# A change to a kernel

A Trainium2 kernel in Tile for eight cores. Each change is traced through the code before it is run; then its result is given, and at the end why.

## The inputs

From the reference program:

~~~python
kernel_name = 'mk_sandwich_d1_jaxref_r8_98fb61'
~~~

The reference program's inputs, by name, type and shape, before any split over the cores:

~~~text
L0_attn_x: bfloat16 [1, 2048, 128]
L0_attn_W_hg: bfloat16 [256, 128]
L0_attn_W_out: bfloat16 [128, 128]
L0_ffn_wqkv: bfloat16 [2, 128, 1536]
L0_ffn_q_scale: bfloat16 [2, 64]
L0_ffn_k_scale: bfloat16 [2, 64]
L0_ffn_wo: bfloat16 [2, 512, 128]
L0_ffn_ln_g: bfloat16 [2, 128]
L0_ffn_ln_b: bfloat16 [2, 128]
L0_ffn_w1: bfloat16 [2, 128, 682]
L0_ffn_b1: bfloat16 [2, 682]
L0_ffn_w2: bfloat16 [2, 341, 128]
L0_ffn_b2: bfloat16 [2, 128]
~~~

## The kernel

This version passes the check below.

~~~python
import numpy as np
import ml_dtypes
import concourse.bass as bass
from concourse import mybir
BF = mybir.dt.bfloat16
F32 = mybir.dt.float32
ACT = mybir.ActivationFunctionType
ALU = mybir.AluOpType
AX = mybir.AxisListType
GROUPS = [list(range(8))]
T = 384
OFF = 100
Q0 = 64
W = T - Q0
def input_shard_spec():
    return {}
def _tables():
    e = np.arange(32) * 2.0
    inv = 1.0 / 10000.0 ** (e / 64.0)
    t = np.arange(T, dtype=np.float64)
    f = inv[:, None] * t[None, :]
    base = (e + 0.4 * 64) / (1.4 * 64)
    sc = base[:, None] ** ((t - T // 2) / 32.0)[None, :]
    planes = (8.0 * np.cos(f) * sc, 8.0 * np.sin(f) * sc, np.cos(f) / sc, np.sin(f) / sc)
    tab = np.stack([np.concatenate([m] * 4, 0) for m in planes], 1)
    return tab.astype(ml_dtypes.bfloat16)
def _masks():
    kk = np.arange(128)[:, None]
    i = np.arange(64)[None, :]
    band = (kk - 64 <= i) & (kk >= i)
    m = np.zeros((2, 128, 2, 64))
    for r in range(2):
        for w in (1, 2):
            ok = band.copy()
            if r == 0:
                qpos, kpos = 64 * w + i, 64 * (w - 1) + kk
                ok &= (kpos >= OFF) | (qpos < OFF)
            m[r, :, w - 1, :] = np.where(ok, 0.0, -30000.0)
    g = np.where(band, 0.0, -30000.0)
    return m, g
def kernel(tc, ins, outs):
    nc = tc.nc
    out = outs[0]
    x = ins["L0_attn_x"]
    V, S, G, PE, SP = nc.vector, nc.scalar, nc.gpsimd, nc.tensor, nc.sync
    tab_d = nc.inline_tensor(_tables(), name="rope_tab")
    mdyn, mgen = _masks()
    cst = np.zeros((128, 776), np.float32)
    cst[:, 0:128] = np.eye(128)
    cst[:, 128:256] = np.eye(128) - 1.0 / 128
    cst[:, 256:448] = np.concatenate([mgen] * 3, 1)
    for h in range(4):
        cst[32 * h : 32 * h + 32, 448 + h] = 1.0
    cst[:, 452] = 1.0 / 128
    cst[:, 456:520] = 1.0
    for h in range(4):
        cst[h, 520 + 32 * h : 520 + 32 * h + 32] = 1.0
        cst[4 + h, 648 + 32 * h : 648 + 32 * h + 32] = 1.0
    cst_d = nc.inline_tensor(cst.astype(ml_dtypes.bfloat16), name="cst")
    per = np.zeros((2, 128, 130), np.float32)
    per[:, :, 0:128] = mdyn.reshape(2, 128, 128)
    per[1, :, 128] = 1.0
    per[0, OFF:, 129] = 1.0
    per[1, :, 129] = 1.0
    per_d = nc.inline_tensor(per.astype(ml_dtypes.bfloat16), name="percore")
    idf_d = nc.inline_tensor(np.eye(128, dtype=np.float32), name="idf")
    with (
        tc.sbuf_pool(name="c", bufs=1) as cp,
        tc.sbuf_pool(name="w", bufs=2) as wp,
        tc.psum_pool(name="px", bufs=1) as pxp,
        tc.psum_pool(name="pb", bufs=2) as pbp,
        tc.psum_pool(name="ps", bufs=3) as psp,
    ):
        def ps(shape, dt=F32):
            return psp.tile(shape, dt, name="ps", tag="ps")
        def big():
            return pbp.tile([128, 2, 512], F32, name="big", tag="big")
        pid = SP.partition_id()
        g0 = nc.s_assert_within(pid * 252 + (1948 - 2048 * ((pid + 7) // 8)), 0, 1948, skip_runtime_bounds_check_because="pid is in 0..7")
        g1 = nc.s_assert_within(pid * 252, 0, 1764, skip_runtime_bounds_check_because="pid is in 0..7")
        first = nc.s_assert_within((pid + 7) // 8, 0, 1, skip_runtime_bounds_check_because="pid is in 0..7")
        xt = cp.tile([128, 3, 128], BF, name="xt")
        SP.dma_start(out=xt[:, 1:3, :], in_=x[0, bass.ds(g1 + 28, 256), :].rearrange("(n p) d -> p n d", p=128))
        SP.dma_start(out=xt[0:OFF, 0, :], in_=x[0, bass.ds(g0, OFF), :])
        SP.dma_start(out=xt[OFF:128, 0, :], in_=x[0, bass.ds(g1, 28), :])
        pc = cp.tile([128, 130], BF, name="pc")
        SP.dma_start(out=pc[:], in_=per_d[bass.ds(first, 1), :, :].rearrange("o p c -> p (o c)"))
        nz = pc[:, 128:129]
        xr = cp.tile([128, 2, 128], BF, name="xr")
        SP.dma_start(out=xr[:], in_=x[0, bass.ds(g1 + 28, 256), :].rearrange("(p n) d -> p n d", n=2))
        cs = cp.tile([128, 776], BF, name="cs")
        whg_n = cp.tile([128, 2, 128], BF, name="whg_n")
        raw = cp.tile([2, 128], BF, name="raw")
        rows = cp.tile([2, 4 * 128], BF, name="rows")
        rows2 = cp.tile([2, 2 * 128 + 682], BF, name="rows2")
        wout_n = cp.tile([128, 128], BF, name="wout_n")
        tab = cp.tile([128, 4, T], BF, name="tab")
        wqkv = cp.tile([128, 2, 1536], BF, name="wqkv")
        wo = cp.tile([128, 2, 4, 128], BF, name="wo")
        w1 = cp.tile([128, 2, 682], BF, name="w1")
        w2 = cp.tile([128, 2, 3, 128], BF, name="w2")
        b2r = cp.tile([1, 2, 128], BF, name="b2r")
        idf = cp.tile([128, 128], F32, name="idf")
        S.dma_start(out=cs[:], in_=cst_d[:, :])
        S.dma_start(out=whg_n[:], in_=ins["L0_attn_W_hg"].rearrange("(c p) d -> p c d", p=128))
        S.dma_start(out=raw[:, 0:64], in_=ins["L0_ffn_q_scale"][:, :])
        S.dma_start(out=raw[:, 64:128], in_=ins["L0_ffn_k_scale"][:, :])
        S.dma_start(out=tab[:, 2:4, :], in_=tab_d[:, 2:4, :])
        G.dma_start(out=rows2[:, 0:128], in_=ins["L0_ffn_ln_g"][:, :])
        G.dma_start(out=rows2[:, 128:256], in_=ins["L0_ffn_ln_b"][:, :])
        G.dma_start(out=rows2[:, 256:938], in_=ins["L0_ffn_b1"][:, :])
        SP.dma_start(out=tab[:, 0:2, :], in_=tab_d[:, 0:2, :])
        SP.dma_start(out=wqkv[:, 0, :], in_=ins["L0_ffn_wqkv"][0, :, :])
        SP.dma_start(out=wout_n[:], in_=ins["L0_attn_W_out"][:, :])
        SP.dma_start(out=w1[:], in_=ins["L0_ffn_w1"].rearrange("l p c -> p l c"))
        SP.dma_start(out=wqkv[:, 1, :], in_=ins["L0_ffn_wqkv"][1, :, :])
        for l in range(2):
            SP.dma_start(out=wo[:, l, :, :], in_=ins["L0_ffn_wo"][l, :, :].rearrange("(c p) d -> p c d", p=128))
        for l in range(2):
            SP.dma_start(out=w2[:, l, 0:2, :], in_=ins["L0_ffn_w2"][l, 0:256, :].rearrange("(c p) d -> p c d", p=128))
        SP.dma_start(out=w2[0:85, :, 2, :], in_=ins["L0_ffn_w2"][:, 256:341, :].rearrange("l p d -> p l d"))
        SP.dma_start(out=b2r[:], in_=ins["L0_ffn_b2"][:, :].rearrange("(o l) d -> o l d", o=1))
        SP.dma_start(out=idf[:], in_=idf_d[:, :])
        ident = cs[:, 0:128]
        cmat = cs[:, 128:256]
        sel4 = cs[:, 448:452]
        invn = cs[:, 452:453]
        ones64 = cs[:, 456:520]
        hsq, hsk = cs[0:8, 520:648], cs[0:8, 648:776]
        eps = cp.tile([128, 1], F32, name="eps")
        onesr = cp.tile([1, W], BF, name="onesr")
        hs = cp.tile([128, T], BF, name="hs")
        h2 = cp.tile([128, T], BF, name="h2")
        sq2 = cp.tile([128, T], BF, name="sq2")
        zer = cp.tile([128, T], BF, name="zer")
        sts = cp.tile([128, 8], F32, name="sts")
        nzf = cp.tile([128, 1], F32, name="nzf")
        msk = cp.tile([128, 5, 64], BF, name="msk")
        sqs = {(g, s): cp.tile([128, 2, T], BF, name=f"sq{g}{s}") for g in range(2) for s in range(2)}
        qk = {(g, s): cp.tile([128, 2, T], BF, name=f"qk{g}{s}") for g in range(2) for s in range(2)}
        X = pxp.tile([128, 512], F32, name="X")
        ldall = cp.tile([128, 2, 4, W], F32, name="ldall")
        chk = cp.tile([128, 2, 20], F32, name="chk")
        XA = cp.tile([128, W], F32, name="XA")
        fin = cp.tile([128, 3, 128], BF, name="fin")
        okf = cp.tile([128, 40], BF, name="okf")
        ch2 = cp.tile([128, 40], F32, name="ch2")
        oki = cp.tile([1, 1], mybir.dt.int32, name="oki")
        st = cp.tile([128, 3, 6], F32, name="stf")
        WARM = T + 8
        def warm(k, start=False):
            for _ in range(k):
                PE.matmul(X[:, WARM:512], lhsT=zer[:, 0:128], rhs=zer[:, 0 : 512 - WARM], start=start, stop=True, skip_group_check=True)
        def warm2(t, k):
            for _ in range(k):
                PE.matmul(t[:, 0:256], lhsT=zer[:, 0:128], rhs=zer[:, 0:256], start=True, stop=True, skip_group_check=True)
        SET6 = "natural_log_exp_and_others"
        ENG = mybir.EngineType
        def tcols(n):
            return slice(0, 128) if n == 0 else slice(127 + n, T, 2)
        def accum(cols, lhsT, rhs, start=False, stop=False):
            for p in range(2):
                c = slice(cols.start + p, cols.stop + p, cols.step)
                PE.matmul(X[64 * p : 64 * p + 64, c], lhsT=lhsT[:, 64 * p : 64 * p + 64], rhs=rhs, start=start, stop=stop, skip_group_check=True)
        def ln_exp(dst, src, n, scale=1.0, bias=None):
            t = wp.tile([128, 24], F32, name="lnt")
            if bias is None:
                S.activation(out=t[:, 0:n], in_=src, func=ACT.Ln, scale=scale)
            else:
                S.activation(out=t[:, 0:n], in_=src, func=ACT.Ln, scale=scale, bias=bias)
            S.activation(out=dst, in_=t[:, 0:n], func=ACT.Exp, scale=-0.5)
        def ln_stats(srcs):
            st = wp.tile([128, 3, 6], F32, name="st")
            mv = wp.tile([128, 3, 2], F32, name="mv")
            for n in (1, 2, 0):
                V.bn_stats(out=st[:, n, :], in_=srcs(n))
            for n in (1, 2, 0):
                V.bn_aggr(out=mv[:, n, :], in_=st[:, n, :])
            r = wp.tile([128, 3], F32, name="r")
            ln_exp(r[:], mv[:, :, 1], 3, bias=eps[:])
            return mv, r
        with tc.manual_schedule(engines={ENG.Activation, ENG.DVE, ENG.PE, ENG.Pool}):
            S.preload_act_table_set(SET6)
            V.memset(zer[:], 0.0)
            V.memset(eps[:], 1e-5)
            V.memset(onesr[:], 1.0)
            V.memset(sq2[:, 0:64], 0.0)
            for g in range(2):
                V.memset(sqs[g, 0][:, :, 0:64], 0.0)
            V.memset(sts[:, 0:1], 0.0)
            V.memset(X[:, 0:1], 0.0)
            vpid = V.partition_id()
            every = cp.tile([128, 8, 2], F32, name="every")
            exchange = tc.collective(replica_groups=GROUPS, shared_outs=[every[:]], sems=1)
            cc = exchange.__enter__()
            warm(24, True)
            for s in range(2):
                G.tensor_copy(
                    out=rows[:, 256 * s : 256 * s + 256].rearrange("l (a h e) -> l a h e", a=2, h=4),
                    in_=raw[:, 64 * s : 64 * s + 64].rearrange("l (a e) -> l a e", a=2).unsqueeze(2).to_broadcast([2, 2, 4, 32]),
                )
            whg = cp.tile([128, 2, 128], BF, name="whg")
            pt = ps([128, 2, 128], BF)
            for c in range(2):
                PE.transpose(pt[:, c, :], whg_n[:, c, :], ident)
            V.tensor_copy(out=whg[:], in_=pt[:])
            warm(12, True)
            mv, r = ln_stats(lambda n: xt[:, n, :])
            S.preload_act_table_set("sigmoid_and_others")
            xn = cp.tile([128, 3, 128], BF, name="xn")
            pt = ps([128, T], BF)
            for n in (1, 2, 0):
                V.tensor_scalar(out=xn[:, n, :], in0=xt[:, n, :], scalar1=mv[:, n, 0:1], scalar2=r[:, n : n + 1], op0=ALU.subtract, op1=ALU.mult)
                PE.transpose(pt[:, 128 * n : 128 * n + 128], xn[:, n, :], ident)
            xnT = cp.tile([128, T], BF, name="xnT")
            V.tensor_copy(out=xnT[:], in_=pt[:])
            ph = big()
            PE.matmul(ph[:, 0, 0:T], lhsT=whg[:, 0, :], rhs=xnT[:], start=True, stop=True)
            PE.matmul(ph[:, 1, 0:T], lhsT=whg[:, 1, :], rhs=xnT[:], start=True, stop=True)
            vecf = cp.tile([128, 2, 12], F32, name="vecf")
            pvec = ps([128, 4, 2], BF)
            for j in range(4):
                PE.transpose(pvec[:, j, :], rows[:, 128 * j : 128 * j + 128], ident[0:2, 0:2])
            V.tensor_copy(out=vecf[:, :, 0:4].rearrange("p l j -> p j l"), in_=pvec[:])
            TA = cp.tile([128, 2, 2, 2, 2, T], BF, name="TA")
            def tables(E, l, s):
                E.tensor_scalar(out=TA[:, l, s, 0, :, :], in0=tab[:, 2 * s : 2 * s + 2, :], scalar1=vecf[:, l, 2 * s : 2 * s + 1], scalar2=None, op0=ALU.mult)
                E.tensor_scalar(out=TA[:, l, s, 1, 0, :], in0=tab[:, 2 * s + 1, :], scalar1=vecf[:, l, 2 * s + 1 : 2 * s + 2], scalar2=-1.0, op0=ALU.mult, op1=ALU.mult)
                E.tensor_scalar(out=TA[:, l, s, 1, 1, :], in0=tab[:, 2 * s, :], scalar1=vecf[:, l, 2 * s + 1 : 2 * s + 2], scalar2=None, op0=ALU.mult)
            wsp = cp.tile([128, 2, 2, 2, 2, 128], BF, name="wsp")
            def split_w(l):
                src = wqkv[:, l, 0:1024].rearrange("p (s h a e) -> p s h a e", s=4, h=4, a=2)
                for a in range(2):
                    G.tensor_copy(
                        out=wsp[:, l, :, :, a, :].rearrange("p s g (h e) -> p (s g) h e", h=4),
                        in_=src[:, :, :, a, :],
                    )
            split_w(0)
            sh = cp.tile([128, T], BF, name="sh")
            sg = cp.tile([128, T], BF, name="sg")
            at = cp.tile([128, T], F32, name="at")
            ga = cp.tile([128, T], BF, name="ga")
            gb = cp.tile([128, T], BF, name="gb")
            bt = cp.tile([128, T], BF, name="bt")
            H = cp.tile([128, 253], F32, name="H")
            hl = cp.tile([128, T], BF, name="hl")
            junk = cp.tile([128, 252], F32, name="junk")
            def sig(a, b):
                S.activation(out=sh[:, a:b], in_=ph[:, 0, a:b], func=ACT.Sigmoid)
                S.activation(out=sg[:, a:b], in_=ph[:, 1, a:b], func=ACT.Sigmoid)
                S.activation(out=at[:, a:b], in_=ph[:, 1, a:b], func=ACT.Sigmoid, scale=-1.0)
            def gb_(a, b):
                V.tensor_scalar(out=ga[:, a:b], in0=sh[:, a:b], scalar1=0.5, scalar2=None, op0=ALU.min)
                V.scalar_tensor_tensor(out=gb[:, a:b], in0=ph[:, 0, a:b], scalar=0.0, in1=ga[:, a:b], op0=ALU.max, op1=ALU.add)
                V.tensor_tensor(out=bt[:, a:b], in0=gb[:, a:b], in1=sg[:, a:b], op=ALU.mult)
            sig(0, 252)
            gb_(0, 252)
            V.tensor_tensor(out=at[:, OFF : OFF + 1], in0=at[:, OFF : OFF + 1], in1=nz, op=ALU.mult)
            V.tensor_tensor_scan(out=H[:, 0:252], data0=at[:, 0:252], data1=bt[:, 0:252], initial=0.0, op0=ALU.mult, op1=ALU.add)
            V.tensor_scalar(out=junk[:], in0=at[:, 0:252], scalar1=1.0, scalar2=None, op0=ALU.mult, op1=ALU.mult, accum_out=H[:, 252:253])
            (recv,) = cc.sems
            inc = cc.remote_dma_broadcast_einops(every[:], H[:, 251:253], remote_sem=recv, repeat="R p f -> S p R f")
            cc.wait_inc(recv, inc, acquire=[every[:]])
            exchange.__exit__(None, None, None)
            sig(252, T)
            split_w(1)
            w1c = cp.tile([128, 2, 682], BF, name="w1c")
            w1g = cp.tile([128, 2, 682], BF, name="w1g")
            b1e = cp.tile([128, 2, 6], F32, name="b1e")
            lbb = cp.tile([128, 2], BF, name="lbb")
            def ffn_w(E, l):
                E.tensor_scalar(out=w1g[:, l, :], in0=w1[:, l, :], scalar1=vecf[:, l, 4:5], scalar2=None, op0=ALU.mult)
            def ffn_b(l):
                pb = ps([128, 6])
                for g in range(2):
                    for c in range(3):
                        n = 128 if c < 2 else 85
                        o = 341 * g + 128 * c
                        PE.matmul(pb[0:n, 3 * g + c : 3 * g + c + 1], lhsT=w1[:, l, o : o + n], rhs=lbb[:, l : l + 1], start=True, stop=True)
                for c in range(3):
                    n = 128 if c < 2 else 85
                    V.tensor_tensor(out=b1e[0:n, l, c::3], in0=pb[0:n, c::3], in1=vecf[0:n, l, 6 + c :: 3], op=ALU.add)
            def ffn_c(l):
                for a, b in ((0, 341), (341, 682)):
                    pcm = ps([128, 512])
                    PE.matmul(pcm[:, 0 : b - a], lhsT=cmat, rhs=w1g[:, l, a:b], start=True, stop=True)
                    V.tensor_copy(out=w1c[:, l, a:b], in_=pcm[:, 0 : b - a])
            S.preload_act_table_set(SET6)
            S.copy(out=hl[:, 0:252], in_=H[:, 0:252])
            wout = cp.tile([128, 128], BF, name="wout")
            pt = ps([128, 128])
            PE.matmul(pt[:], lhsT=wout_n[:], rhs=cmat, start=True, stop=True)
            S.copy(out=wout[:], in_=pt[:])
            gb_(252, T)
            V.tensor_tensor_scan(out=hl[:, 252:T], data0=at[:, 252:T], data1=bt[:, 252:T], initial=H[:, 251:252], op0=ALU.mult, op1=ALU.add)
            cpr = cp.tile([128, T], BF, name="cpr")
            V.tensor_tensor_scan(out=cpr[:], data0=at[:], data1=zer[:], initial=1.0, op0=ALU.mult, op1=ALU.add)
            pv = ps([128, 8, 2], BF)
            for j in range(2):
                PE.transpose(pv[:, j, :], rows2[:, 128 * j : 128 * j + 128], ident[0:2, 0:2])
            for g in range(2):
                for c in range(3):
                    n = 128 if c < 2 else 85
                    o = 256 + 341 * g + 128 * c
                    PE.transpose(pv[0:n, 2 + 3 * g + c, :], rows2[:, o : o + n], ident[0:2, 0:2])
            V.tensor_copy(out=vecf[:, :, 4:6].rearrange("p l j -> p j l"), in_=pv[:, 0:2, :])
            V.tensor_copy(out=lbb[:], in_=pv[:, 1, :])
            for c in range(3):
                n = 128 if c < 2 else 85
                V.tensor_copy(out=vecf[0:n, :, 6 + c :: 3][:, :, 0:2].rearrange("p l j -> p j l"), in_=pv[0:n, 2 + c :: 3, :][:, 0:2, :])
            warm(16, True)
            po = ps([128, 3, 128])
            for n in range(3):
                PE.matmul(po[:, n, :], lhsT=hl[:, tcols(n)], rhs=wout[:], start=(n == 0), stop=False, skip_group_check=True)
            V.tensor_tensor_scan(out=sts[:, 1:8], data0=every[:, 0:7, 1], data1=every[:, 0:7, 0], initial=0.0, op0=ALU.mult, op1=ALU.add)
            woutc = cp.tile([128, 128], BF, name="woutc")
            carry = cp.tile([128, 1], F32, name="carry")
            V.tensor_copy(out=carry[:], in_=sts[:, bass.ds(vpid, 1)])
            V.tensor_scalar(out=woutc[:], in0=wout[:], scalar1=carry[:], scalar2=None, op0=ALU.mult)
            for n in range(3):
                PE.matmul(po[:, n, :], lhsT=cpr[:, tcols(n)], rhs=woutc[:], start=False, stop=(n == 2), skip_group_check=True)
            ffn_w(G, 0)
            tables(G, 1, 1)
            tables(V, 0, 1)
            tables(V, 0, 0)
            warm(38, True)
            qb = cp.tile([128, 3], F32, name="qb")
            scr = cp.tile([128, 3, 128], BF, name="scr")
            for n in range(3):
                S.activation(out=scr[:, n, :], in_=po[:, n, :], func=ACT.Square, accum_out=qb[:, n : n + 1])
            rb = cp.tile([128, 3], F32, name="rb")
            ln_exp(rb[:], qb[:], 3, scale=1.0 / 128, bias=eps[:])
            x1 = cp.tile([128, 3, 128], F32, name="x1")
            for n in (1, 2, 0):
                V.scalar_tensor_tensor(out=x1[:, n, :], in0=po[:, n, :], scalar=rb[:, n : n + 1], in1=xt[:, 0, :] if n == 0 else xr[:, n - 1, :], op0=ALU.mult, op1=ALU.add)
            mv, r = ln_stats(lambda n: x1[:, n, :])
            V.tensor_copy(out=nzf[:], in_=nz)
            V.tensor_copy(out=msk[:, 0:2, :], in_=pc[:, 0:128].rearrange("p (w q) -> p w q", q=64))
            V.tensor_copy(out=msk[:, 2:5, :], in_=cs[:, 256:448].rearrange("p (w q) -> p w q", q=64))
            y = cp.tile([128, 3, 128], BF, name="y")
            warm(6, True)
            for i, n in enumerate((1, 2, 0)):
                V.tensor_scalar(out=y[:, n, :], in0=x1[:, n, :], scalar1=mv[:, n, 0:1], scalar2=r[:, n : n + 1], op0=ALU.subtract, op1=ALU.mult)
            def shifted(dst, lo):
                S.copy(out=dst[:, lo:T], in_=X[:, lo:T])
                S.activation(out=dst[64:128, OFF : OFF + 1], in_=X[64:128, OFF : OFF + 1], func=ACT.Copy, scale=nzf[64:128, :])
            def layer(l, exact):
                K0 = 64 * l
                pj, ab, sums, ssp, tps = {}, {}, {}, {}, {}
                def lo_(s):
                    return Q0 if s == 0 else K0
                def proj(g, s):
                    pj[g, s] = big()
                    for a in range(2):
                        PE.matmul(pj[g, s][:, a, lo_(s) : T], lhsT=wsp[:, l, s, g, a, :], rhs=hs[:, lo_(s) : T], start=True, stop=True)
                def evac(g, s):
                    ab[g, s] = wp.tile([128, 2, T], BF, name="ab", bufs=4)
                    if (g, s) == (0, 1):
                        for a in range(2):
                            S.copy(out=ab[g, s][:, a, lo_(s) : T], in_=pj[g, s][:, a, lo_(s) : T])
                    else:
                        S.copy(out=ab[g, s][:, :, lo_(s) : T], in_=pj[g, s][:, :, lo_(s) : T])
                def square(E, g, s):
                    d = sqs[g, s][:, :, lo_(s) : T]
                    if E is S:
                        S.activation(out=d, in_=ab[g, s][:, :, lo_(s) : T], func=ACT.Square)
                    else:
                        E.tensor_tensor(out=d, in0=ab[g, s][:, :, lo_(s) : T], in1=ab[g, s][:, :, lo_(s) : T], op=ALU.mult)
                def ssq(g, s):
                    if s == 1:
                        ssp[g] = ps([128, 3, 8])
                    for n in range(3):
                        for a in range(2):
                            PE.matmul(ssp[g][:, n, 4 * s : 4 * s + 4], lhsT=sqs[g, s][:, a, 128 * n : 128 * n + 128], rhs=sel4, start=(a == 0), stop=(a == 1), skip_group_check=True)
                def prods(g, s, mid=None):
                    lo = lo_(s)
                    tps[g, s] = []
                    for a in range(2):
                        t = wp.tile([128, 2, T], BF, name=f"tp{a}")
                        V.tensor_tensor(out=t[:, :, lo:T], in0=ab[g, s][:, a, lo:T].unsqueeze(1).to_broadcast([128, 2, T - lo]), in1=TA[:, l, s, a, :, lo:T], op=ALU.mult)
                        if a == 0 and mid is not None:
                            mid()
                        tps[g, s].append(t)
                def add(E, g, s):
                    lo = lo_(s)
                    sums[g, s] = wp.tile([128, 2, T], BF, name=f"sm{g}{s}", bufs=1)
                    E.tensor_tensor(out=sums[g, s][:, :, lo:T], in0=tps[g, s][0][:, :, lo:T], in1=tps[g, s][1][:, :, lo:T], op=ALU.add)
                rns, rTs, prts, pbs = {}, {}, {}, {}
                def norm1(g):
                    ss = wp.tile([128, 24], F32, name="ss")
                    V.tensor_scalar(out=ss[:], in0=ssp[g][:].rearrange("p n h -> p (n h)"), scalar1=1e-24, scalar2=None, op0=ALU.max)
                    rns[g] = wp.tile([128, 3, 8], BF, name="rn")
                    ln_exp(rns[g][:].rearrange("p n h -> p (n h)"), ss[:], 24)
                def norm2a(g):
                    prt = ps([8, T], BF)
                    for n in range(3):
                        PE.transpose(prt[:, 128 * n : 128 * n + 128], rns[g][:, n, :], ident)
                    prts[g] = prt
                def norm2b(g):
                    rTs[g] = wp.tile([8, T], BF, name="rT")
                    V.tensor_copy(out=rTs[g][:], in_=prts[g][:])
                def norm3a(g, s):
                    lo = lo_(s)
                    pbs[g, s] = ps([128, T])
                    PE.matmul(pbs[g, s][:, lo:T], lhsT=hsq if s == 0 else hsk, rhs=rTs[g][:, lo:T], start=True, stop=True)
                def norm3b(g, s):
                    lo = lo_(s)
                    V.tensor_tensor(out=qk[g, s][:, :, lo:T], in0=pbs[g, s][:, lo:T].unsqueeze(1).to_broadcast([128, 2, T - lo]), in1=sums[g, s][:, :, lo:T], op=ALU.mult)
                va = wp.tile([128, 3, 512], BF, name="va")
                vb = wp.tile([128, 2, 512], BF, name="vb")
                pvs = {}
                def vproj(ns):
                    pvs[ns] = big()
                    for i, n in enumerate(ns):
                        PE.matmul(pvs[ns][:, i, :], lhsT=hs[:, 128 * n : 128 * n + 128], rhs=wqkv[:, l, 1024:1536], start=True, stop=True)
                def vcopy(ns):
                    S.copy(out=va[:, ns[0] : ns[-1] + 1, :], in_=pvs[ns][:, 0 : len(ns), :])
                pT = wp.tile([128, 8, W], BF, name="pT")
                oT = wp.tile([128, 4, W], BF, name="oT")
                pxs = {}
                def masks(c):
                    pxs[c] = big()
                    for i in range(2):
                        PE.matmul(pxs[c][:, i, 0:W], lhsT=ident, rhs=msk[:].rearrange("p w q -> p (w q)"), start=True, stop=False, skip_group_check=True)
                def rowmax(c):
                    g, j = c // 2, c % 2
                    for i in range(2):
                        p = 64 * j + 32 * i
                        nm = wp.tile([128, 5], BF, name="nm")
                        V.memset(nm[:], 0.0)
                        for ws in ((1, 2, 3, 4), (5,)):
                            pm = ps([64, 4, 128])
                            for k, w in enumerate(ws):
                                PE.matmul(pm[:, k, :], lhsT=msk[:, w - 1, :], rhs=ident, start=(k == 0), stop=False, skip_group_check=True)
                            for k, w in enumerate(ws):
                                for a in range(2):
                                    PE.matmul(pm[:, k, :], lhsT=qk[g, 0][p : p + 32, a, 64 * w : 64 * (w + 1)], rhs=qk[g, 1][p : p + 32, a, 64 * (w - 1) : 64 * (w + 1)], start=False, stop=(k == len(ws) - 1 and a == 1), skip_group_check=True, tile_position=(p, 0))
                            V.tensor_reduce(out=nm[0:64, ws[0] - 1 : ws[-1]], in_=pm[:, 0 : len(ws), :], axis=AX.X, op=ALU.max, negate=True)
                        for w in range(1, 6):
                            PE.matmul(pxs[c][:, i, 64 * (w - 1) : 64 * w], lhsT=nm[:, w - 1 : w].to_broadcast([128, 128]), rhs=ident[:, 0:64], start=False, stop=False, skip_group_check=True)
                def sims(c):
                    g, j = c // 2, c % 2
                    px = pxs[c]
                    if exact:
                        rowmax(c)
                    for w in range(1, 6):
                        for a in range(2):
                            for i in range(2):
                                p = 64 * j + 32 * i
                                PE.matmul(px[:, i, 64 * (w - 1) : 64 * w], lhsT=qk[g, 1][p : p + 32, a, 64 * (w - 1) : 64 * (w + 1)], rhs=qk[g, 0][p : p + 32, a, 64 * w : 64 * (w + 1)], start=False, stop=(w == 5 and a == 1), skip_group_check=True, tile_position=(p, 0))
                    S.activation(out=pT[:, 2 * c : 2 * c + 2, :], in_=px[:, :, 0:W], func=ACT.Exp)
                pos = {}
                def attn_mm(c):
                    den, num = pos[c] = ps([128, W]), ps([128, W])
                    for i in range(2):
                        h = 2 * c + i
                        PE.matmul(den[64 * i : 64 * i + 64, :], lhsT=ones64, rhs=pT[:, h, :], start=True, stop=True, skip_group_check=True)
                    for w in (1, 3, 5, 2, 4):
                        for i in range(2):
                            h = 2 * c + i
                            vv = va[:, (w - 1) // 2, :] if w % 2 else vb[:, w // 2 - 1, :]
                            PE.matmul(num[64 * i : 64 * i + 64, 64 * (w - 1) : 64 * w], lhsT=vv[:, 64 * h : 64 * h + 64], rhs=pT[:, h, 64 * (w - 1) : 64 * w], start=True, stop=True, skip_group_check=True)
                def attn_norm(c):
                    den, num = pos[c]
                    ld = ldall[:, l, c, :]
                    S.activation(out=ld, in_=den[:], func=ACT.Ln)
                    rc = wp.tile([128, W], BF, name="rc")
                    S.activation(out=rc[:], in_=ld, func=ACT.Exp, scale=-1.0)
                    V.tensor_tensor(out=oT[:, c, :], in0=num[:], in1=rc[:], op=ALU.mult)
                def wo_mm(c):
                    accum(slice(Q0, T), wo[:, l, c, :], oT[:, c, :], stop=(c == 3))
                jk = ps([128, 512])
                warm2(jk, 6 if l == 0 else 4)
                shifted(hs, K0)
                proj(0, 1)
                proj(0, 0)
                evac(0, 1)
                evac(0, 0)
                prods(0, 1)
                add(G, 0, 1)
                proj(1, 1)
                warm(8)
                square(S, 0, 1)
                square(V, 0, 0)
                evac(1, 1)
                ssq(0, 1)
                ssq(0, 0)
                prods(0, 0)
                add(G, 0, 0)
                norm1(0)
                proj(1, 0)
                evac(1, 0)
                prods(1, 1)
                add(G, 1, 1)
                warm(10)
                norm2a(0)
                vproj((0, 1))
                norm2b(0)
                norm3a(0, 1)
                norm3a(0, 0)
                warm(5)
                square(S, 1, 1)
                square(S, 1, 0)
                vcopy((0, 1))
                prods(1, 0)
                vproj((2,))
                vcopy((2,))
                SP.dma_start(out=vb[0:64, :, :], in_=va[64:128, 0:2, :])
                SP.dma_start(out=vb[64:128, :, :], in_=va[0:64, 1:3, :])
                ssq(1, 1)
                ssq(1, 0)
                warm(8)
                norm3b(0, 1)
                norm1(1)
                norm3b(0, 0)
                add(V, 1, 0)
                norm2a(1)
                masks(0)
                norm2b(1)
                sims(0)
                norm3a(1, 1)
                norm3b(1, 1)
                norm3a(1, 0)
                norm3b(1, 0)
                masks(1)
                sims(1)
                masks(2)
                warm(4)
                attn_mm(0)
                masks(3)
                attn_norm(0)
                sims(2)
                sims(3)
                warm(6)
                attn_mm(1)
                attn_norm(1)
                warm(8)
                attn_mm(2)
                attn_norm(2)
                warm(6)
                attn_mm(3)
                attn_norm(3)
                if not exact:
                    SP.dma_start(
                        out=chk[:, l, :],
                        in_=ldall[0:128:64, l, :, :].rearrange("s c q -> s (c q)").rearrange("s (x f) -> s x f", f=20),
                    )
                warm(6)
                if l == 0 and not exact:
                    tables(G, 1, 0)
                    ffn_w(G, 1)
                for c in range(4):
                    wo_mm(c)
                shifted(h2, Q0)
                if not exact:
                    ffn_b(l)
                    ffn_c(l)
                jk = ps([128, 512])
                warm2(jk, 1)
                if l == 1:
                    for p in range(2):
                        V.tensor_copy(out=XA[64 * p : 64 * p + 64, :], in_=X[64 * p : 64 * p + 64, Q0 + p : T + p])
                pc_ = ps([128, T])
                PE.matmul(pc_[:, Q0:T], lhsT=cmat, rhs=h2[:, Q0:T], start=True, stop=True)
                S.activation(out=sq2[:, Q0:T], in_=pc_[:, Q0:T], func=ACT.Square)
                warm2(jk, 3)
                pv = ps([128, 3])
                for n in range(3):
                    PE.matmul(pv[:, n : n + 1], lhsT=sq2[:, 128 * n : 128 * n + 128], rhs=invn, start=True, stop=True)
                r2 = wp.tile([128, 3], BF, name="r2")
                ln_exp(r2[:], pv[:], 3, bias=eps[:])
                S.preload_act_table_set("gelu_and_others")
                pb = ps([128, T])
                for n in range(3):
                    a = Q0 if n == 0 else 0
                    PE.matmul(pb[:, 128 * n + a : 128 * n + 128], lhsT=r2[:, n : n + 1].to_broadcast([128, 128]), rhs=ident[:, a:128], start=True, stop=True, skip_group_check=True)
                warm2(jk, 2)
                hn = wp.tile([128, W], BF, name="hn")
                V.tensor_tensor(out=hn[:], in0=pb[:, Q0:T], in1=h2[:, Q0:T], op=ALU.mult)
                hg = wp.tile([128, 3, W], BF, name="hg")
                pas = []
                for c in range(3):
                    n = 128 if c < 2 else 85
                    if c % 2 == 0:
                        t = big()
                    pg, pa = ps([128, W])[0:n, :], t[0:n, c % 2, 0:W]
                    PE.matmul(pg, lhsT=w1c[:, l, 341 + 128 * c : 341 + 128 * c + n], rhs=hn[:], start=True, stop=True)
                    PE.matmul(pa, lhsT=w1c[:, l, 128 * c : 128 * c + n], rhs=hn[:], start=True, stop=True)
                    pas.append((n, pg, pa))
                check = l == 1 and not exact
                if check:
                    chf = chk[:].rearrange("p l f -> p (l f)")
                    V.tensor_tensor(out=ch2[:], in0=chf, in1=chf, op=ALU.mult)
                    V.tensor_scalar(out=okf[:], in0=ch2[:], scalar1=41.0 * 41.0, scalar2=None, op0=ALU.is_le)
                    pk = ps([1, 40])
                    PE.matmul(pk[:], lhsT=ones64[:, 0:1], rhs=okf[:], start=True, stop=True)
                for c, (n, pg, pa) in enumerate(pas):
                    gg = wp.tile([128, W], BF, name="gg", bufs=3)
                    S.activation(out=gg[0:n, :], in_=pg, func=ACT.Gelu, bias=b1e[0:n, l, 3 + c : 4 + c])
                    V.scalar_tensor_tensor(out=hg[0:n, c, :], in0=pa, scalar=b1e[0:n, l, c : c + 1], in1=gg[0:n, :], op0=ALU.add, op1=ALU.mult)
                if check:
                    V.tensor_reduce(out=oki[:], in_=pk[:], axis=AX.X, op=ALU.min)
                S.preload_act_table_set(SET6)
                if l == 0:
                    accum(slice(Q0, T), b2r[:, l, :], onesr[:])
                    warm(6)
                    for c in range(3):
                        n = 128 if c < 2 else 85
                        accum(slice(Q0, T), w2[0:n, l, c, :], hg[0:n, c, :], stop=(c == 2))
                return hg
            def fcols(n):
                return slice(96 - Q0, 128 - Q0) if n == 0 else slice(127 + n - Q0, W, 2)
            spans = ((1, 0), (2, 0), (0, 96))
            def network(exact):
                for i, n in enumerate((1, 2, 0)):
                    accum(tcols(n), y[:, n, :], ident, start=(i == 0), stop=(i == 2))
                for l in range(2):
                    hg = layer(l, exact)
                for n, p0 in spans:
                    pf = pfs[n][p0:128, :]
                    PE.matmul(pf, lhsT=XA[:, fcols(n)], rhs=idf[:], start=(n == 1), stop=False, skip_group_check=True)
                    PE.matmul(pf, lhsT=onesr[:, 0 : 128 - p0], rhs=b2r[:, 1, :], start=False, stop=False, skip_group_check=True)
                for c in range(3):
                    k = 128 if c < 2 else 85
                    for n, p0 in spans:
                        PE.matmul(pfs[n][p0:128, :], lhsT=hg[0:k, c, fcols(n)], rhs=w2[0:k, 1, c, :], start=False, stop=(c == 2), skip_group_check=True)
            pfs = {n: X[:, 128 * n : 128 * n + 128] for n in range(3)}
            mv = cp.tile([128, 3, 2], F32, name="mvf")
            r = cp.tile([128, 3], F32, name="rf")
            fo = cp.tile([128, 3, 128], F32, name="fo")
            t0 = cp.tile([128, 1], F32, name="t0")
            finx = cp.tile([128, 3, 128], BF, name="finx")
            def stats(n, p0):
                V.bn_stats(out=st[p0:128, n, :], in_=pfs[n][p0:128, :])
                V.bn_aggr(out=mv[p0:128, n, :], in_=st[p0:128, n, :])
            def apply(dst, n, p0):
                V.tensor_scalar(out=fo[p0:128, n, :], in0=pfs[n][p0:128, :], scalar1=mv[p0:128, n, 0:1], scalar2=r[p0:128, n : n + 1], op0=ALU.subtract, op1=ALU.mult)
                V.tensor_tensor(out=dst[p0:128, n, :], in0=fo[p0:128, n, :], in1=x1[p0:128, n, :], op=ALU.add)
            def final_stats():
                stats(1, 0)
                stats(2, 0)
                ln_exp(r[:, 1:3], mv[:, 1:3, 1], 2, bias=eps[:])
                stats(0, 96)
                S.activation(out=t0[96:128, :], in_=mv[96:128, 0, 1:2], func=ACT.Ln, bias=eps[96:128, :])
                S.activation(out=r[96:128, 0:1], in_=t0[96:128, :], func=ACT.Exp, scale=-0.5)
            network(False)
            final_stats()
            okv = nc.values_load(oki[:], min_val=0, max_val=128, skip_runtime_bounds_check_because="a count of 128 rows")
            apply(fin, 1, 0)
            apply(fin, 2, 0)
            apply(fin, 0, 96)
            with tc.If(okv < 128):
                network(True)
                final_stats()
                apply(finx, 1, 0)
                apply(finx, 2, 0)
                apply(finx, 0, 96)
                G.tensor_copy(out=fin[:, 1:3, :], in_=finx[:, 1:3, :])
                G.tensor_copy(out=fin[96:128, 0, :], in_=finx[96:128, 0, :])
            allf = cp.tile([128, 8, 256], BF, name="allf")
            with tc.collective(replica_groups=GROUPS, shared_outs=[allf[:]], sems=1) as cc:
                (recv,) = cc.sems
                inc = cc.remote_dma_broadcast_einops(allf[:], fin[:, 1:3, :].rearrange("p n d -> p (n d)"), remote_sem=recv, repeat="R p f -> S p R f")
                cc.wait_inc(recv, inc, acquire=[allf[:]])
            o2 = out[0, :, :]
            SP.dma_start(out=o2[0:28, :], in_=fin[OFF:128, 0, :])
            SP.dma_start(out=o2[28:284, :].rearrange("(p j) d -> p (j d)", j=2), in_=fin[:, 1:3, :].rearrange("p n d -> p (n d)"))
            body = o2[284:2048, :].rearrange("(r p j) d -> p r (j d)", p=126, j=2)
            SP.dma_start(out=body[:, 0:4, :], in_=allf[2:128, 1:5, :])
            S.dma_start(out=body[:, 4:7, :], in_=allf[2:128, 5:8, :])
~~~

## The check

Each version is built for the chip and then run in the instruction-level simulator with its race detector on. The run must end, and the outputs must be finite and agree with the reference within bounds. A version can fail by a data race, a semaphore race, a deadlock, NaN or inf, wrong values, a read of memory that it has not written, or a refusal by the build. The simulator fills memory that was never written with NaN and refuses most reads of bytes that still belong to an earlier tile. Tile gives a tile its slot at its first write; tiles of one tag take their slots in the order in which the code first writes them, while other ready work may be reordered; a deadlock over slots is found when the kernel is built.

## Change 1, to the kernel above

~~~diff
--- before.py
+++ after.py
@@ -114,13 +114,6 @@
         SP.dma_start(out=wout_n[:], in_=ins["L0_attn_W_out"][:, :])
         SP.dma_start(out=w1[:], in_=ins["L0_ffn_w1"].rearrange("l p c -> p l c"))
         SP.dma_start(out=wqkv[:, 1, :], in_=ins["L0_ffn_wqkv"][1, :, :])
-        for l in range(2):
-            SP.dma_start(out=wo[:, l, :, :], in_=ins["L0_ffn_wo"][l, :, :].rearrange("(c p) d -> p c d", p=128))
-        for l in range(2):
-            SP.dma_start(out=w2[:, l, 0:2, :], in_=ins["L0_ffn_w2"][l, 0:256, :].rearrange("(c p) d -> p c d", p=128))
-        SP.dma_start(out=w2[0:85, :, 2, :], in_=ins["L0_ffn_w2"][:, 256:341, :].rearrange("l p d -> p l d"))
-        SP.dma_start(out=b2r[:], in_=ins["L0_ffn_b2"][:, :].rearrange("(o l) d -> o l d", o=1))
-        SP.dma_start(out=idf[:], in_=idf_d[:, :])
         ident = cs[:, 0:128]
         cmat = cs[:, 128:256]
         sel4 = cs[:, 448:452]
@@ -134,6 +127,7 @@
         sq2 = cp.tile([128, T], BF, name="sq2")
         zer = cp.tile([128, T], BF, name="zer")
         sts = cp.tile([128, 8], F32, name="sts")
+        mk = cp.tile([128, 1], F32, name="mk")
         nzf = cp.tile([128, 1], F32, name="nzf")
         msk = cp.tile([128, 5, 64], BF, name="msk")
         sqs = {(g, s): cp.tile([128, 2, T], BF, name=f"sq{g}{s}") for g in range(2) for s in range(2)}
@@ -242,9 +236,9 @@
             ga = cp.tile([128, T], BF, name="ga")
             gb = cp.tile([128, T], BF, name="gb")
             bt = cp.tile([128, T], BF, name="bt")
-            H = cp.tile([128, 253], F32, name="H")
+            HP = cp.tile([128, 252, 2], F32, name="HP")
+            cpr = cp.tile([128, T], BF, name="cpr")
             hl = cp.tile([128, T], BF, name="hl")
-            junk = cp.tile([128, 252], F32, name="junk")
             def sig(a, b):
                 S.activation(out=sh[:, a:b], in_=ph[:, 0, a:b], func=ACT.Sigmoid)
                 S.activation(out=sg[:, a:b], in_=ph[:, 1, a:b], func=ACT.Sigmoid)
@@ -256,12 +250,20 @@
             sig(0, 252)
             gb_(0, 252)
             V.tensor_tensor(out=at[:, OFF : OFF + 1], in0=at[:, OFF : OFF + 1], in1=nz, op=ALU.mult)
-            V.tensor_tensor_scan(out=H[:, 0:252], data0=at[:, 0:252], data1=bt[:, 0:252], initial=0.0, op0=ALU.mult, op1=ALU.add)
-            V.tensor_scalar(out=junk[:], in0=at[:, 0:252], scalar1=1.0, scalar2=None, op0=ALU.mult, op1=ALU.mult, accum_out=H[:, 252:253])
+            V.tensor_tensor_scan(out=HP[:, :, 0], data0=at[:, 0:252], data1=bt[:, 0:252], initial=0.0, op0=ALU.mult, op1=ALU.add)
+            V.tensor_tensor_scan(out=HP[:, :, 1], data0=at[:, 0:252], data1=zer[:, 0:252], initial=1.0, op0=ALU.mult, op1=ALU.add)
             (recv,) = cc.sems
-            inc = cc.remote_dma_broadcast_einops(every[:], H[:, 251:253], remote_sem=recv, repeat="R p f -> S p R f")
+            inc = cc.remote_dma_broadcast_einops(every[:], HP[:, 251, :], remote_sem=recv, repeat="R p f -> S p R f")
             cc.wait_inc(recv, inc, acquire=[every[:]])
             exchange.__exit__(None, None, None)
+            G.memset(wo[0:1, 0, 0, 0:1], 0.0)
+            for l in range(2):
+                SP.dma_start(out=wo[:, l, :, :], in_=ins["L0_ffn_wo"][l, :, :].rearrange("(c p) d -> p c d", p=128))
+            for l in range(2):
+                SP.dma_start(out=w2[:, l, 0:2, :], in_=ins["L0_ffn_w2"][l, 0:256, :].rearrange("(c p) d -> p c d", p=128))
+            SP.dma_start(out=w2[0:85, :, 2, :], in_=ins["L0_ffn_w2"][:, 256:341, :].rearrange("l p d -> p l d"))
+            SP.dma_start(out=b2r[:], in_=ins["L0_ffn_b2"][:, :].rearrange("(o l) d -> o l d", o=1))
+            SP.dma_start(out=idf[:], in_=idf_d[:, :])
             sig(252, T)
             split_w(1)
             w1c = cp.tile([128, 2, 682], BF, name="w1c")
@@ -286,15 +288,15 @@
                     PE.matmul(pcm[:, 0 : b - a], lhsT=cmat, rhs=w1g[:, l, a:b], start=True, stop=True)
                     V.tensor_copy(out=w1c[:, l, a:b], in_=pcm[:, 0 : b - a])
             S.preload_act_table_set(SET6)
-            S.copy(out=hl[:, 0:252], in_=H[:, 0:252])
+            S.copy(out=hl[:, 0:252], in_=HP[:, :, 0])
+            S.copy(out=cpr[:, 0:252], in_=HP[:, :, 1])
             wout = cp.tile([128, 128], BF, name="wout")
             pt = ps([128, 128])
             PE.matmul(pt[:], lhsT=wout_n[:], rhs=cmat, start=True, stop=True)
             S.copy(out=wout[:], in_=pt[:])
             gb_(252, T)
-            V.tensor_tensor_scan(out=hl[:, 252:T], data0=at[:, 252:T], data1=bt[:, 252:T], initial=H[:, 251:252], op0=ALU.mult, op1=ALU.add)
-            cpr = cp.tile([128, T], BF, name="cpr")
-            V.tensor_tensor_scan(out=cpr[:], data0=at[:], data1=zer[:], initial=1.0, op0=ALU.mult, op1=ALU.add)
+            V.tensor_tensor_scan(out=hl[:, 252:T], data0=at[:, 252:T], data1=bt[:, 252:T], initial=HP[:, 251, 0:1], op0=ALU.mult, op1=ALU.add)
+            V.tensor_tensor_scan(out=cpr[:, 252:T], data0=at[:, 252:T], data1=zer[:, 252:T], initial=HP[:, 251, 1:2], op0=ALU.mult, op1=ALU.add)
             pv = ps([128, 8, 2], BF)
             for j in range(2):
                 PE.transpose(pv[:, j, :], rows2[:, 128 * j : 128 * j + 128], ident[0:2, 0:2])
@@ -303,47 +305,64 @@
                     n = 128 if c < 2 else 85
                     o = 256 + 341 * g + 128 * c
                     PE.transpose(pv[0:n, 2 + 3 * g + c, :], rows2[:, o : o + n], ident[0:2, 0:2])
+            warm(16, True)
+            po0, po1 = ps([128, 1, 128]), ps([128, 2, 128])
+            po = lambda n: po0[:, 0, :] if n == 0 else po1[:, n - 1, :]
+            for n in range(3):
+                PE.matmul(po(n), lhsT=hl[:, tcols(n)], rhs=wout[:], start=(n < 2), stop=False, skip_group_check=True)
+            nm = cp.tile([128, 3], F32, name="nm")
+            xc = cp.tile([128, 3, 128], F32, name="xc")
+            scr = cp.tile([128, 3, 128], BF, name="scr")
+            xin = lambda n: xt[:, 0, :] if n == 0 else xr[:, n - 1, :]
+            for n in range(3):
+                S.activation(out=scr[:, n, :], in_=xin(n), func=ACT.Copy, scale=-1.0 / 128, accum_out=nm[:, n : n + 1])
+            for n in range(3):
+                S.activation(out=xc[:, n, :], in_=xin(n), func=ACT.Identity, bias=nm[:, n : n + 1])
+            V.tensor_tensor_scan(out=sts[:, 1:8], data0=every[:, 0:7, 1], data1=every[:, 0:7, 0], initial=0.0, op0=ALU.mult, op1=ALU.add)
+            woutc = cp.tile([128, 128], BF, name="woutc")
+            V.tensor_scalar(out=woutc[:], in0=wout[:], scalar1=sts[:, bass.ds(vpid, 1)], scalar2=None, op0=ALU.mult)
+            for n in range(3):
+                PE.matmul(po(n), lhsT=cpr[:, tcols(n)], rhs=woutc[:], start=False, stop=(n != 1), skip_group_check=True)
+            ffn_w(G, 0)
+            tables(G, 1, 1)
             V.tensor_copy(out=vecf[:, :, 4:6].rearrange("p l j -> p j l"), in_=pv[:, 0:2, :])
             V.tensor_copy(out=lbb[:], in_=pv[:, 1, :])
             for c in range(3):
                 n = 128 if c < 2 else 85
                 V.tensor_copy(out=vecf[0:n, :, 6 + c :: 3][:, :, 0:2].rearrange("p l j -> p j l"), in_=pv[0:n, 2 + c :: 3, :][:, 0:2, :])
-            warm(16, True)
-            po = ps([128, 3, 128])
-            for n in range(3):
-                PE.matmul(po[:, n, :], lhsT=hl[:, tcols(n)], rhs=wout[:], start=(n == 0), stop=False, skip_group_check=True)
-            V.tensor_tensor_scan(out=sts[:, 1:8], data0=every[:, 0:7, 1], data1=every[:, 0:7, 0], initial=0.0, op0=ALU.mult, op1=ALU.add)
-            woutc = cp.tile([128, 128], BF, name="woutc")
-            carry = cp.tile([128, 1], F32, name="carry")
-            V.tensor_copy(out=carry[:], in_=sts[:, bass.ds(vpid, 1)])
-            V.tensor_scalar(out=woutc[:], in0=wout[:], scalar1=carry[:], scalar2=None, op0=ALU.mult)
-            for n in range(3):
-                PE.matmul(po[:, n, :], lhsT=cpr[:, tcols(n)], rhs=woutc[:], start=False, stop=(n == 2), skip_group_check=True)
-            ffn_w(G, 0)
-            tables(G, 1, 1)
+            qb = cp.tile([128, 3, 2], F32, name="qb")
+            rb = cp.tile([128, 3], F32, name="rb")
+            qx = cp.tile([128, 3], F32, name="qx")
+            st0 = cp.tile([128, 6], F32, name="st0")
+            r = cp.tile([128, 3], F32, name="r")
+            x1 = cp.tile([128, 3, 128], F32, name="x1")
+            x1c = cp.tile([128, 3, 128], F32, name="x1c")
+            y = cp.tile([128, 3, 128], BF, name="y")
+            V.bn_stats(out=st0[:], in_=po(0))
+            V.bn_aggr(out=qb[:, 0, :], in_=st0[:])
             tables(V, 0, 1)
-            tables(V, 0, 0)
             warm(38, True)
-            qb = cp.tile([128, 3], F32, name="qb")
-            scr = cp.tile([128, 3, 128], BF, name="scr")
-            for n in range(3):
-                S.activation(out=scr[:, n, :], in_=po[:, n, :], func=ACT.Square, accum_out=qb[:, n : n + 1])
-            rb = cp.tile([128, 3], F32, name="rb")
-            ln_exp(rb[:], qb[:], 3, scale=1.0 / 128, bias=eps[:])
-            x1 = cp.tile([128, 3, 128], F32, name="x1")
+            rt = 128.0**-0.5
+            for n in (1, 2):
+                S.activation(out=scr[:, n, :], in_=po(n), func=ACT.Square, scale=rt, accum_out=qb[:, n, 1:2])
+            ln_exp(rb[:], qb[:, :, 1], 3, bias=eps[:])
             for n in (1, 2, 0):
-                V.scalar_tensor_tensor(out=x1[:, n, :], in0=po[:, n, :], scalar=rb[:, n : n + 1], in1=xt[:, 0, :] if n == 0 else xr[:, n - 1, :], op0=ALU.mult, op1=ALU.add)
-            mv, r = ln_stats(lambda n: x1[:, n, :])
+                V.scalar_tensor_tensor(out=x1c[:, n, :], in0=po(n), scalar=rb[:, n : n + 1], in1=xc[:, n, :], op0=ALU.mult, op1=ALU.add)
+                S.activation(out=scr[:, n, :], in_=x1c[:, n, :], func=ACT.Square, scale=rt, accum_out=qx[:, n : n + 1])
+            ln_exp(r[:], qx[:], 3, bias=eps[:])
             V.tensor_copy(out=nzf[:], in_=nz)
             V.tensor_copy(out=msk[:, 0:2, :], in_=pc[:, 0:128].rearrange("p (w q) -> p w q", q=64))
             V.tensor_copy(out=msk[:, 2:5, :], in_=cs[:, 256:448].rearrange("p (w q) -> p w q", q=64))
-            y = cp.tile([128, 3, 128], BF, name="y")
+            V.tensor_copy(out=mk[:], in_=pc[:, 129:130])
             warm(6, True)
-            for i, n in enumerate((1, 2, 0)):
-                V.tensor_scalar(out=y[:, n, :], in0=x1[:, n, :], scalar1=mv[:, n, 0:1], scalar2=r[:, n : n + 1], op0=ALU.subtract, op1=ALU.mult)
-            def shifted(dst, lo):
+            V.tensor_scalar(out=y[:, 1, :], in0=x1c[:, 1, :], scalar1=r[:, 1:2], scalar2=None, op0=ALU.mult)
+            S.activation(out=y[:, 2, :], in_=x1c[:, 2, :], func=ACT.Copy, scale=r[:, 2:3])
+            V.tensor_scalar(out=y[:, 0, :], in0=x1c[:, 0, :], scalar1=r[:, 0:1], scalar2=mk[:], op0=ALU.mult, op1=ALU.mult)
+            tables(V, 0, 0)
+            def shifted(dst, lo, fix):
                 S.copy(out=dst[:, lo:T], in_=X[:, lo:T])
-                S.activation(out=dst[64:128, OFF : OFF + 1], in_=X[64:128, OFF : OFF + 1], func=ACT.Copy, scale=nzf[64:128, :])
+                if fix:
+                    S.activation(out=dst[64:128, OFF : OFF + 1], in_=X[64:128, OFF : OFF + 1], func=ACT.Copy, scale=nzf[64:128, :])
             def layer(l, exact):
                 K0 = 64 * l
                 pj, ab, sums, ssp, tps = {}, {}, {}, {}, {}
@@ -471,7 +490,7 @@
                     accum(slice(Q0, T), wo[:, l, c, :], oT[:, c, :], stop=(c == 3))
                 jk = ps([128, 512])
                 warm2(jk, 6 if l == 0 else 4)
-                shifted(hs, K0)
+                shifted(hs, K0, l > 0)
                 proj(0, 1)
                 proj(0, 0)
                 evac(0, 1)
@@ -546,12 +565,15 @@
                         in_=ldall[0:128:64, l, :, :].rearrange("s c q -> s (c q)").rearrange("s (x f) -> s x f", f=20),
                     )
                 warm(6)
+                if l == 1 and not exact:
+                    for n in range(3):
+                        G.tensor_scalar(out=x1[:, n, :], in0=x1c[:, n, :], scalar1=nm[:, n : n + 1], scalar2=None, op0=ALU.subtract)
                 if l == 0 and not exact:
                     tables(G, 1, 0)
                     ffn_w(G, 1)
                 for c in range(4):
                     wo_mm(c)
-                shifted(h2, Q0)
+                shifted(h2, Q0, l > 0)
                 if not exact:
                     ffn_b(l)
                     ffn_c(l)
~~~

### Trace

1. The hunks, in order.
- Hunk 1 removes the SP loads of `wo`, `w2`, `b2r` and `idf` from the preamble.
- Hunk 2 adds `mk` [128,1] F32.
- Hunk 3 drops `H` and `junk`, adds `HP` [128,252,2] F32 and moves `cpr` earlier.
- Hunk 4 writes both scans into `HP`, broadcasts `HP[:, 251, :]`, and re-adds the loads behind `G.memset(wo[0:1, 0, 0, 0:1], 0.0)`.
- Hunk 5 copies from `HP` into `hl` and `cpr`, and seeds the tail scans from `HP[:, 251, 0:1]` and `HP[:, 251, 1:2]`.
- Hunk 6 splits `po` into `po0` and `po1` (tag `ps`) and adds `nm`, `xc`, `x1c`, `qx` and `st0`. It uses `sts[:, bass.ds(vpid, 1)]` directly as a scalar. It reorders the `vecf`/`lbb` copies against `ffn_w(G, 0)`, scales `y[:, 0, :]` by `mk`, and gives `shifted` a `fix` argument.
- Hunk 7 changes the calls of `shifted`. Hunk 8 forms `x1` on Pool in layer 1.

2. Moved loads. Does a reader come before the new position? The first reader of `wo` is `wo_mm` in `layer`. `w2`, `b2r` and `idf` are read at the end of `layer` or in `network`. All come later in the code. The one-element memset is overwritten by the `l == 0` load, which covers `wo[:, 0, :, :]`, so it only orders that load behind Pool. `w2[0:85, :, 2, :]` is still the only part of chunk 2 read, with `k` or `n` equal to 85. This closes.

3. Scans into `HP`. Trip 0 of the second scan gives `at[0]*1.0 + zer[0]`, trip 1 gives `at[1]*at[0]`, and trip 251 gives the product over 0..251. `zer` is memset at the head of the schedule. The old message was `H[:, 251:253]`, state then product. The new one is `HP[:, 251, 0]` state and `HP[:, 251, 1]` product, two adjacent F32. The consumer reads `every[:, 0:7, 1]` as multiplier and `every[:, 0:7, 0]` as addend, which agrees. The tail scans cover 252..383 and the two S copies cover 0..251, so `hl` and `cpr` are each written over all 384 columns before the matmuls. Closed by `initial=HP[:, 251, 1:2]`.

4. PSUM slots of tag `ps`, three slots. The order is `pt` (for `wout`), `pv`, `po0`, `po1`, then `jk`. `po1` needs the slot of `pt` or an older tile; `S.copy(out=wout[:], in_=pt[:])` frees it and does not depend on `po1`. While `pv`, `po0` and `po1` are live, no other `ps` tile is first written. `jk` in `layer` needs one slot, and the V copies of `pv` stand before it on V. There is no cycle.

5. Accumulation flags. `start=(n < 2)` gives start to `po0` and to `po1` column block 0. The `n = 2` matmul has no start and writes columns whose bits the `n = 1` start has just cleared in that bank, so it overwrites. This is the idiom that the Trainium skill's PSUM page gives for two groups in one bank. The `cpr` matmuls then add. `stop=(n != 1)` sets stop once for each bank. Correct.

6. Statistics. `wout` is built with `cmat`, so `po` has zero mean along its 128 columns, and `woutc` keeps this. The variance from `bn_aggr` in `qb[:, 0, 1]` therefore equals the mean square, and for n=1,2 `Square` with `scale=rt` sums to the mean square in `qb[:, n, 1:2]`. `nm` is minus the mean of the input, `xc` is centred, and `x1c = po*rb + xc` is centred. `qx` is its variance. In layer 1, `x1c - nm` restores the mean before `apply` reads `x1`. All are written before use.

7. `mk` and `fix`. On core 0, `per[0, OFF:, 129] = 1`, so rows below 100 of `y[:, 0, :]` are zero. At column 100, partitions 64..127 of `X` hold token 99, which is zero in layer 0, so skipping the fix there is consistent. `mk` is copied from `pc[:, 129:130]` before its read. Closed.

8. `vecf` columns 4 and up. Who writes `vecf[:, 0, 4:5]` before its first read? The earlier writer is `V.tensor_copy(out=vecf[:, :, 0:4]...)`, covering columns 0..3 only. Columns 4 and 5 are written only by `V.tensor_copy(out=vecf[:, :, 4:6].rearrange("p l j -> p j l"), in_=pv[:, 0:2, :])`. In the old code this stood ahead of `ffn_w(G, 0)`. In the new code the order is:
- the `cpr` matmuls;
- `ffn_w(G, 0)`;
- `tables(G, 1, 1)`;
- the V copy into `vecf[:, :, 4:6]`.

`ffn_w` executes `E.tensor_scalar(out=w1g[:, l, :], in0=w1[:, l, :], scalar1=vecf[:, l, 4:5], ...)`. It is a function, but its instruction is traced at the call, so it reads column 4 at that point in program order.

9. Could the scheduler place the V copy first? Dependencies follow the traced order: a read followed by a write of the same bytes makes the write wait for the read. Pool and DVE are in the `manual_schedule` set as well. The V copy thus comes after the Pool read on every schedule. No memset of `vecf` exists, and the tile comes from `cp` with `bufs=1`, so column 4 has never been written under that name.

10. Does the value matter? `w1g[:, 0, :]` feeds `ffn_c(0)`, which forms `w1c[:, 0, :]` for every layer-0 gate and value matmul. If the bytes were only NaN-filled, NaN would reach `hn @ w1c` and then the output. `tables(G, 1, 1)` reads columns 2 and 3 and is sound. `ffn_w(G, 1)` runs in layer 0, after the copy, and is sound.

11. Remaining operands. `scalar1=sts[:, bass.ds(vpid, 1)]` is a [128,1] F32 SBUF scalar at a register-held column. The old copy from the same address shows the index to be V's own, and the SBUF page states no ban on register-held starts. The Trainium skill does not say more. `G.tensor_scalar` for `x1` has only SBUF operands, so Pool touches no PSUM. The activations with `accum_out` write SBUF.

12. Weighing. One fault stands and is certain on every schedule: `ffn_w(G, 0)` reads `vecf[:, 0, 4:5]` before the only instruction that writes it. The expected first failure is a read of never-written memory. The nearest alternative is the same fault reported as NaN in `w1g`. A refusal over the dynamic scalar is a lesser possibility.

Verdict before the run: it reads memory that it has not written, or goes out of bounds (chance of passing: 3 in 100).

### Result

The version read memory that it had not written, or went out of bounds.

~~~text
concourse.bass_interp.WorkerFailure: Worker process crashed during simulation: 4 (exit code 1), 8 (exit code 1)
Worker 4 raised RuntimeError: Attempt to read data for sbuf tensor vecf_258 (id: 56) accessed memory that's uninitialized
(The other workers' errors are in this exception's `raised`, and on stderr.)
~~~

## Trying a fix

Step 8 found this fault: workers 4 and 8 crashed, and worker 4's message names `vecf_258`, whose column 4 `ffn_w(G, 0)` reads before its only writer. The copy into `vecf[:, :, 4:6]` must precede that call; moving this one line keeps the rest of the new order.

~~~diff
--- before.py
+++ after.py
@@ -324,7 +324,7 @@
             for n in range(3):
                 PE.matmul(po(n), lhsT=cpr[:, tcols(n)], rhs=woutc[:], start=False, stop=(n != 1), skip_group_check=True)
+            V.tensor_copy(out=vecf[:, :, 4:6].rearrange("p l j -> p j l"), in_=pv[:, 0:2, :])
             ffn_w(G, 0)
             tables(G, 1, 1)
-            V.tensor_copy(out=vecf[:, :, 4:6].rearrange("p l j -> p j l"), in_=pv[:, 0:2, :])
             V.tensor_copy(out=lbb[:], in_=pv[:, 1, :])
             for c in range(3):
~~~

The copy now writes columns 4 and 5 before Pool reads column 4. It needs only the `pv` transposes, which precede it, and Vector never waits for Pool there, so no cycle arises. No tile or slot is added. `b1e` reads columns 6 and up only in `ffn_b`, after their copies. The first failure may have hidden a fault in the register-held scalar from `sts`, the masked `y` or the late `x1`; recounting finds none. Chance of passing: 88 in 100.

The patched version passed the check.

The run confirms that, with column 4 written first, the rest of change 1 passes together; it proves no other hunk alone, and the patched version was not run on a chip. The patch cures the fault and adds only the order that the read needs. The `vecf` copies of columns 6 and up and the `lbb` copy stay behind both calls in the code. Moving `ffn_w(G, 0)` below the copy instead would also trace the write before the read.

## Why change 1 failed

Tile orders accesses by the traced program: a read traced before a write makes the write wait for it, so the only writer cannot supply that read. The rule comes from the way Tile tracks accesses, and the run bears it out. In the original kernel the copy was traced ahead of the Pool call, and that order alone protected it. A chip would be harmed: `w1g[:, 0, :]` would be scaled by whatever SBUF held, and `ffn_c(0)` builds `w1c` from it (not run).

The trace in hindsight. Steps 8 and 9 decided it, and both hold. Step 1 slips in one detail: hunk 7 changes only the `hs` call of `shifted`, and hunk 8 changes the `h2` call as well as forming `x1`. Step 10's NaN alternative is settled by the message, which reports the read itself as the first failure. Step 11 left the register-held column of `sts[:, bass.ds(vpid, 1)]` partly open; the patched version keeps that line, so the build and simulator accept it, which settles nothing about the chip. The moved loads, `HP`, the `po0`/`po1` flags and the slot order of steps 2 to 5 also remain in the patched version.

To carry over. When a change reorders instructions or calls of helper functions, expand each call into the columns it reads and check that earlier traced writes together cover all those columns; a write to other columns of the same tile does not count.
